# A change to a kernel

A Trainium2 kernel in raw Bass. Each change is traced through the code before it is run; then its result is given, and at the end why.

## The inputs

From the reference program:

~~~python
kernel_name = 'mk_gnn_preln_d4_gnn_r32_31c411'
~~~

The reference program's inputs, by name, type and shape:

~~~text
x: float32 [256, 512]
src: int32 [8192]
dst: int32 [8192]
edge_attr_20: float32 [8192, 20]
edge_attr_3: float32 [8192, 3]
edge_attr_64: float32 [8192, 64]
edge_type_8: int32 [8192]
edge_weight: float32 [8192]
L0_gnn_W: float32 [512, 512]
L0_gnn_b: float32 [512]
L1_gnn_W: float32 [512, 512]
L1_gnn_a_src: float32 [8, 64]
L1_gnn_a_dst: float32 [8, 64]
L1_gnn_et_emb: float32 [8, 8]
L1_gnn_ln_gamma: float32 [512]
L1_gnn_ln_beta: float32 [512]
L2_gnn_W_in2f_s: float32 [128, 128]
L2_gnn_W_in2f_v: float32 [128, 128]
L2_gnn_Wf1: float32 [20, 128]
L2_gnn_bf1: float32 [128]
L2_gnn_Wf2: float32 [128, 768]
L2_gnn_bf2: float32 [768]
L2_gnn_W1_s: float32 [256, 128]
L2_gnn_W1_v: float32 [256, 128]
L2_gnn_W2_s: float32 [128, 128]
L2_gnn_W2_v: float32 [128, 128]
L3_gnn_W1: float32 [1088, 512]
L3_gnn_b1: float32 [512]
L3_gnn_W2: float32 [512, 512]
L3_gnn_b2: float32 [512]
L3_gnn_W3: float32 [1024, 512]
L3_gnn_b3: float32 [512]
L3_gnn_W4: float32 [512, 512]
L3_gnn_b4: float32 [512]
L3_gnn_gamma: float32 [512]
L3_gnn_beta: float32 [512]
~~~

## The kernel

This version passes the check below. Parts that the changes do not touch are left out, as marked.

~~~python
from contextlib import ExitStack
import numpy as np
import concourse.bass as bass
from concourse import mybir
F32 = mybir.dt.float32
F32R = mybir.dt.float32r
BF16 = mybir.dt.bfloat16
I32 = mybir.dt.int32
U8 = mybir.dt.uint8
ALU = mybir.AluOpType
ACT = mybir.ActivationFunctionType
AX = mybir.AxisListType.X
P = 128
# ... lines 14 to 16 left out
C = 512
KC = C // P
T = E // P
G = 4
GE = G * P
NG = T // G
# ... lines 23 to 38 left out
KP = 8
KT = 10
FILTER_A = (0, 2, 3, 4, 6, 7, 8, 10, 12)
FILTER_R = (12, 15, 17, 20, 22, 25, 27, 30, 32)
def gnn_stack(nc, d, out, layers=4):
    with ExitStack() as ctx:
        sems = {}
        def sem(name):
            if name not in sems:
                sems[name] = ctx.enter_context(nc.semaphore(name))
            return sems[name]
        def sb(name, shape, dt=F32):
            return ctx.enter_context(nc.sbuf_tensor(name, shape, dt))
        def under(name, words, dt=BF16):
            with nc.sbuf_tensor(name, [P, words * (2 if dt == BF16 else 1)], dt) as t:
                return t
        PS = ctx.enter_context(nc.psum_tensor("PS", [P, 8 * BANK], F32))
        def bank(k, n=1):
            return PS[:, k * BANK:(k + n) * BANK]
        node_row = sb("node_row", [P, N])
        node_col = sb("node_col", [P, NH])
        ident = sb("ident", [P, P])
        src_row = sb("src_row", [P, E], U8)
        dst_row = sb("dst_row", [P, E], U8)
        src_col = sb("src_col", [P, T])
        dst_col = sb("dst_col", [P, T])
        idx_raw = sb("idx_raw", [P, 2, T], I32)
        idx_bytes = sb("idx_bytes", [P, 2, T], U8)
        rows8 = nc.dram_tensor("rows8", (2, E), U8, kind="Internal").ap()
        ew = sb("ew", [P, T])
# ... lines 69 to 75 stand in the diff
        mv = sb("mv", [P, NH, 2])
        mlog2 = sb("mlog2", [P, 1])
        a_col = sb("a_col", [P, 2, KC])
        l2_table = nc.dram_tensor("l2_filter_w", (T, P, C), F32, kind="Internal").ap()
        nt = sb("nt", [P, 2, NH, HD])
        rs = sb("rs", [P, 4, NH])
        ST_16 = under("ST_16", 2 * NH * GE)
        ST = sb("ST", [P, 2, NH, GE], F32R)
        DT_16 = under("DT_16", 2 * NH * GE)
        DT = sb("DT", [P, 2, NH, GE], F32R)
        EN_16 = under("EN_16", 2 * G * N)
        EN = sb("EN", [P, 2, G, N], F32R)
        TAB_16 = under("TAB_16", 4 * NH * C)
        TAB = sb("TAB", [P, 2, 2, NH, C], F32R)
        MSG_16 = under("MSG_16", 4 * 1024)
        MSG = sb("MSG", [P, 2, 2, 1024], F32R)
        HT_16 = under("HT_16", 4 * KC * GE)
        HT = sb("HT", [P, 2, 2, KC, GE], F32R)
        WF2_32 = under("WF2_32", 2 * C, F32)
        WF2 = sb("WF2", [P, 2, C], F32R)
        BF2 = sb("BF2", [P, C], F32R)
        W2S_16 = under("W2S_16", 2 * KC * C)
        W2S = sb("W2S", [P, 2, KC, C], F32R)
        B2 = sb("B2", [P, C])
        WEA = sb("WEA", [P, 2, C], F32R)
        EA_32 = under("EA_32", 2 * GE, F32)
        EA = sb("EA", [P, 2, GE], F32R)
        EB_16 = under("EB_16", 2 * GE)
        EB = sb("EB", [P, 2, GE], F32R)
# ... lines 105 to 124 left out
        block = ctx.enter_context(nc.Block())
        def u(off, *shape):
            n = int(np.prod(shape))
            a = U[:, off:off + n]
            if len(shape) == 2:
                a = a.rearrange("p (a b) -> p a b", a=shape[0])
            if len(shape) == 3:
                a = a.rearrange("p (a b c) -> p a b c", a=shape[0], b=shape[1])
            return a
        f = lambda ap: ap.bitcast(F32)
        def flat(t):
# ... lines 136 to 142 stand in the diff
        type_factor = EB_16[:].bitcast(F32)[:, 0:T * HD].rearrange("p (t h) -> p t h", t=T)
        SN16 = [t[:, 0:T // 2 * N].rearrange("p (t n) -> p t n", t=T // 2) for t in (TAB_16, W2S_16)]
        P24 = TAB_16[:, 4 * NH * C:4 * NH * C + 3 * T * HD].rearrange(
            "p (t w h) -> p t w h", t=T, w=3)
        hWs = [EN[:, k].rearrange("p g n -> p (g n)").rearrange("p (h c) -> p h c", h=NH) for k in range(2)]
        adjT = DT[:, 0].rearrange("p h e -> p (h e)")[:, 0:NH * N].rearrange("p (h n) -> p h n", h=NH)
        A_sd = u(3420, KC * 2 * HD)
        Wa = u(3484, KC, 2 * HD)
        src_neg = u(0, T)
        idx_runs = u(128, 2, T).bitcast(I32)
        dis = u(400, NH)
# ... lines 154 to 158 left out
        active = u(1024, T, HD)
        d_bits = u(1536, T * HD)
        d_bits2 = V[:, 3]
        w_bits = u(2048, T * HD)
        g_bits = u(2560, T * HD)
        g16 = u(3072, 256).bitcast(BF16).rearrange("p (t h) -> p t h", t=T)
        w16 = u(3328, 256).bitcast(BF16).rearrange("p (t h) -> p t h", t=T)
        masks = [t[:].rearrange("p (q e) -> p q e", q=NQ // 2) for t in (ST_16, DT_16)]
        digits = W2S_16[:].rearrange("p (q e) -> p q e", q=NQ)
        S_a, S_b = u(0, NH, NQ * HD), u(256, NH, NQ * HD)
        l1_m = u(0, 2, C)
# ... lines 170 to 176 stand in the diff
        l2_agg = u(0, NH, 8, F)
        aggT = WN[:].rearrange("p a b -> p (a b)").rearrange("p (a b) -> p a b", a=8)
        SV = u(2048, 4, N)
        s2 = u(3072, 2, N)
        agg3 = u(0, NH, C)
        h3T = WF2_32[:].rearrange("p (a b) -> p a b", a=KC)
        r_y, r_v, r_sq = u(3090, T), u(3090 + T, T), u(3090 + 2 * T, T, 3)
        uppers = lambda k: NQ if k else NQ // 2
# ... lines 185 to 191 stand in the diff
            return bank(5 + t % 2) if t < KT * G else bank(6)
        def filter_stage(t):
            if t < KP * G:
                return WN[:, t % 4], f"filter_out{t % 4}", t // 4
            n = t - KP * G
            return late[n % 4], f"filter_late{n % 4}", n // 4
        def loop_tile(t):
# ... lines 199 to 210 stand in the diff
        LAG = 5
        def l3_tile(g, m):
            n = g * G + m - LAG
            if isinstance(g, int) and not 0 <= n < T:
                return None
            return n, (m - LAG) % G
        def l3_units(g, steps, a):
            for m in range(steps):
                if a:
                    yield "a", g * G + m, m
                if l3_tile(g, m) is not None:
# ... lines 222 to 237 left out
        def load(eng, dst, src, name):
            eng.dma_start(dst, src).then_inc(sem("in_" + name), 16)
# ... lines 240 to 242 left out
        def _(sp):
            load(sp, X[:], d["x"], "x")
            load(sp, idx_raw[:], d["idx_cols"], "idx")
            load(sp, idx_runs, d["idx_rows"].rearrange("a (p c) -> p a c", p=P), "idx_runs")
            load(sp, WN[:], d["L0_WT"], "L0_W")
            load(sp, V[:, 0], row(d["L0_b"]), "L0_b")
            if layers > 2:
                load(sp, Yv[:], d["ea3"], "ea3")
            sp.wait_ge(sem("idx_bytes"), 1)
            sp.dma_start(rows8.rearrange("a (p c) -> p a c", p=P), idx_bytes[:]).then_inc(sem("rows8"), 16)
            load(sp, ew[:], d["ew"], "ew")
            if layers > 1:
                load(sp, a_col[:], d["a_cols"], "l1_vectors")
            if layers > 1:
                load(sp, emb[:], d["emb"], "l1_vectors")
            if layers > 1:
                load(sp, typ, d["types"], "types")
            if layers > 2:
                load(sp, Win[:], d["Win"], "l2_weights")
            if layers > 2:
                load(sp, Wf1[:], d["Wf1"], "l2_weights")
            if layers > 2:
                load(sp, bf1[:], d["bf1"], "l2_weights")
            if layers > 2:
                load(sp, W1sv[:], d["W1sv"], "l2_weights")
            if layers > 2:
                load(sp, W2sv[:], d["W2sv"], "l2_weights")
            if layers > 2:
                load(sp, raw_f[:, 0], d["Wf2"][:, 0:4 * F], "l2_filter")
                load(sp, raw_f[0:1, 1], d["bf2"][:, 0:4 * F], "l2_filter")
                load(sp, raw_f[32:33, 1], d["bf2"][:, 0:4 * F], "l2_filter")
            def rbf(g):
                if g >= 2:
                    sp.wait_ge(sem("f_h_ps"), g - 1)
                sp.dma_start(fT[:, g % 2], d["ea20T"][:, g * GE:(g + 1) * GE]).then_inc(sem(f"in_rbf{g % 2}"), 16)
            def filter_store(t):
                stage, name, _ = filter_stage(t)
                sp.wait_ge(sem("f_ev"), t + 1)
                sp.dma_start(l2_table[t], stage).then_inc(sem(name), 16)
            sp.wait_ge(sem("rows8"), 16)
            load(sp, dst_row[:], row(rows8[1]), "dst_row")
            load(sp, src_row[:], row(rows8[0]), "src_row")
            if layers > 1:
                load(sp, LW[:, 0:KC], d["L1_W"], "L1_Wn")
                load(sp, V[:, 1], row(d["L1_gamma"]), "l1_affine")
                load(sp, V[:, 2], row(d["L1_beta"]), "l1_affine")
                sp.wait_ge(sem("l0_count"), 1)
                load(sp, L1W, d["L1_WT"], "L1_W")
                sp.wait_ge(sem("f_split"), 2)
                rbf(0)
                rbf(1)
                rbf(2)
                rbf(3)
                for c in range(NCH):
                    for t in range(FILTER_A[c], FILTER_A[c + 1]):
                        filter_store(t)
                        if t % G == G - 1 and t // G + 4 < KP + 2:
                            rbf(t // G + 4)
                for t in range(FILTER_R[0], FILTER_R[-1]):
# ... lines 302 to 310 stand in the diff
                        sp.wait_ge(sem("l2_msg"), t - 3)
                    else:
                        sp.wait_ge(sem(f"filter_out{t}"), 16 * KP)
                    if t >= KP * G:
                        _, name, k = filter_stage(t)
                        sp.wait_ge(sem(name), 16 * (k + 1))
# ... lines 317 to 331 stand in the diff
            if layers > 3:
                sp.wait_ge(sem("l1_out"), 1)
                load(sp, V[:, 0], row(d["L3_b3"]), "l3_vectors")
                load(sp, V[:, 1], row(d["L3_b4"]), "l3_vectors")
                load(sp, V[:, 2], row(d["L3_gamma"]), "l3_vectors")
                load(sp, V[:, 3], row(d["L3_beta"]), "l3_vectors")
                sp.wait_ge(sem("l2_out"), 1)
                load(sp, WN[:], d["L3_W2"], "L3_W2")
                for r in range(2):
                    load(sp, u(0, 3, C)[64 * r:64 * r + 64, 0], d["W1c"], "l3_edge_weights")
                for r in (64, 96):
                    load(sp, u(0, 3, C)[r:r + 1, 1], d["L3_b1"], "l3_edge_weights")
                load(sp, B2[:], row(d["L3_b2"]), "l3_b2")
                def feats(g, wait):
                    if wait:
                        sp.wait_ge(sem("l3_ea"), g)
                    for r in range(2):
                        sp.dma_start(ea_raw[64 * r:64 * r + 64, :],
                                     d["ea64T"][:, bass.ds(g * GE, GE)]).then_inc(sem("in_ea"), 16)
                feats(0, False)
                for g in range(1, NG):
                    feats(g, True)
# ... lines 354 to 360 stand in the diff
        @block.gpsimd
        def _(pool):
            pool.iota(node_row[:], [[1, N]], base=0, channel_multiplier=0,
                      allow_small_or_imprecise_dtypes=True).then_inc(sem("iotas"), 1)
            pool.iota(node_col[:], [[P, NH]], base=0, channel_multiplier=1,
                      allow_small_or_imprecise_dtypes=True).then_inc(sem("iotas"), 1)
            pool.iota(part[:, 2:3].bitcast(I32), [[0, 1]], base=0, channel_multiplier=1).then_inc(sem("iotas"), 1)
            pool.iota(upper[:], [[1, NQ], [0, HD]], base=0, channel_multiplier=0,
                      allow_small_or_imprecise_dtypes=True).then_inc(sem("iotas"), 1)
            for a, v in ((ones, 1.0), (BF2, 0.0), (WEA, 0.0)):
                pool.memset(f(a[:]), v).then_inc(sem("fills"), 1)
            pool.memset(A_sd, 0.0).then_inc(sem("fills"), 1)
            def onehot_T(dst, row_, b, g):
                for h in range(NH):
# ... lines 375 to 384 stand in the diff
                        pool.wait_ge(sem("l1_hs_ps"), g * G - G)
                    onehot_T(ST, src_row, b, g).then_inc(sem("l1_st"), 1)
                pool.wait_ge(sem("in_dst_row"), 16)
                pool.wait_ge(sem("in_src_row"), 16)
                pool.wait_ge(sem("l1_mg_ps"), 1)
                for g in range(NG):
                    sources(g, g % 2, g >= 2)
            if layers > 2:
                def targets(g, b, wait):
                    if wait:
                        pool.wait_ge(sem("l2_g_ps"), g * G - G)
                    onehot_T(DT, dst_row, b, g).then_inc(sem("l2_onehots"), 1)
                def columns(g, b, wait):
                    if wait:
                        pool.wait_ge(sem("l2_scat"), g * G - G)
                    else:
                        pool.wait_ge(sem("l1_scat"), T - G + b * G)
                    for j in range(G):
                        t = g * G + j
                        last = pool.tensor_scalar(EN[:, b, j], node_row[:], src_col[:, t:t + 1], None, ALU.is_equal)
# ... lines 405 to 418 stand in the diff
        @block.scalar
        def _(act):
            chain = Chain(act, "act_chain")
            act.preload_act_table_set("natural_log_exp_and_others")
            def rsqrt_guess(tag, v, y):
                act.wait_ge(sem("rsqrt_v"), RSQRT.index(tag) + 1)
                chain(act.activation(y, v, ACT.Ln))
                act.activation(y, y, ACT.Exp, scale=-0.5).then_inc(sem("rsqrt_y"), 1)
            def norm(tag):
                rsqrt_guess(tag, rs[:, 0], rs[:, 1])
            def transposed(tag, k0, dst):
# ... lines 430 to 435 left out
            def sources(t0, t1):
                fl = lambda a: a.rearrange("p a b -> p (a b)")
                for t in range(t0, t1, G):
                    for j in range(t, t + G):
                        last = act.activation(fl(SN16[1][:, j:j + 1]), node_row16[:], ACT.Square,
                                              bias=src_neg[:, T // 2 + j:T // 2 + j + 1])
                    chain(last)
                    act.activation(fl(SN16[1][:, t:t + G]), fl(SN16[1][:, t:t + G]), ACT.Relu, bias=1.0,
                                   scale=-1.0).then_inc(sem("l0_sources"), 1)
            norm("n0")
            act.wait_ge(sem("src_neg"), 1)
            sources(0, G)
            transposed("n0", 3, hT)
            sources(G, 3 * G)
            if layers > 2:
                rsqrt_guess("r2", r_v, r_y)
            sources(3 * G, T // 2 - G)
            if layers > 2:
                act.wait_ge(sem("in_l2_filter"), 48)
                act.wait_ge(sem("fills"), 3)
                act.activation(WF2[:, 0], raw_f[:, 0], ACT.Copy)
# ... lines 457 to 474 stand in the diff
                if k:
                    act.wait_ge(sem(name), 16 * k)
                act.activation(stage, filter_bank(t), ACT.Copy, scale=ew[:, t:t + 1]).then_inc(sem("f_ev"), 1)
            if layers > 1:
                act.wait_ge(sem("l1_wa_ps"), 1)
                act.activation(Wa.rearrange("p a b -> p (a b)"), bank(2)[:, 64:128], ACT.Copy).then_inc(sem("l1_wa"), 1)
                norm("n1")
                act.preload_act_table_set("softplus")
                transposed("n1", 3, hT)
                act.wait_ge(sem("in_l2_weights"), 80)
                filter_soft(0)
                if layers > 2:
                    act.wait_ge(sem("in_ew"), 16)
                    filter_soft(1)
                    for t in range(KP * G):
# ... lines 490 to 494 left out
                        if t % G == G - 1 and t // G + 2 < KP:
                            filter_soft(t // G + 2)
# ... lines 497 to 499 left out
                act.preload_act_table_set("softplus")
                def onehots_E(g, b, free):
                    if free:
                        act.wait_ge(sem("l1_scat"), g * G - G)
                    act.activation(EN[:, b].rearrange("p a b -> p (a b)"),
                                   EN16[:, bass.ds(g * G, G)].rearrange("p a b -> p (a b)"),
                                   ACT.Copy).then_inc(sem("l1_en"), 1)
                def tile(t, q, free):
                    act.wait_ge(sem("l1_msg"), t + 1)
                    if free:
                        act.wait_ge(sem("l1_scat"), t - 1)
                    act.activation(MSG[:, q, 0, 0:C], l1_m[:, q], ACT.Copy).then_inc(sem("l1_hi"), 1)
# ... lines 512 to 518 stand in the diff
                onehots_E(0, 0, False)
                group(0, 0, True, False)
                group(0, 1, False, False)
                for i in range(1, NG // 2 - 1):
                    group(i, 0, False, False)
# ... lines 524 to 531 stand in the diff
                    filter_evict(t)
            if layers > 2:
                norm("n2")
                act.preload_act_table_set("softplus")
                for t in range(KP * G + G, KT * G):
                    filter_evict(t)
                for k in range(NH):
                    act.wait_ge(sem("turned_ps"), 2 * TURNS.index("n2") + k + 1)
                    act.activation(hT[:, :, k * P:(k + 1) * P], bank(3 + k).rearrange("p (a b) -> p a b", a=4),
                                   ACT.Copy).then_inc(sem("turned"), 1)
                for k in range(NH):
                    act.wait_ge(sem("l2_tab_ps"), k + 1)
# ... lines 544 to 554 left out
                    if free:
                        act.wait_ge(sem("l2_lo"), t - 1)
                    for k in range(3):
                        last = act.activation(l2_m[:, q, 2 + k], l2_m[:, q, 8], ACT.Copy,
                                              scale=Yv[:, bass.ds(t, 1), k])
                    last.then_inc(sem("l2_outer"), 1)
                def group(i, b, first, last):
                    g = i * 2 + b
                    for j in range(G):
                        t = g * G + j
                        start = first and b == 0
                        outer(t, j % 2, not (start and j < 2))
# ... lines 567 to 575 stand in the diff
                    group(i, 0, False, False)
                    group(i, 1, False, False)
                group(NG // 2 - 1, 0, False, False)
                group(NG // 2 - 1, 1, False, True)
                act.wait_ge(sem("l2_aggT_ps"), 1)
                for k in (0, 3):
                    act.activation(aggT[:, 2 * k:2 * k + 2].rearrange("p a b -> p (a b)"), bank(4 + k),
                                   ACT.Copy).then_inc(sem("l2_aggT_act"), 1)
                act.wait_ge(sem("l2_S_ps"), 1)
                act.activation(s2[:, 0], bank(4)[:, 0:N], ACT.Softplus).then_inc(sem("l2_S_ln"), 1)
                act.preload_act_table_set("natural_log_exp_and_others")
            if layers > 3:
# ... lines 588 to 594 left out
                def activated(kind, n, j, p):
                    y = l3_scratch(kind, n, j)
                    if kind == "a":
                        act.wait_ge(sem("l3a_ps"), n + 1)
                        hi, x = HT[:, p, 0, j], bank(j)
                        if n >= 2 * G:
                            act.wait_ge(sem("l3b_ps"), n - j - G)
                    else:
                        act.wait_ge(sem("l3b_x"), n + 1)
                        hi, x = MSG[:, j // 2, 0, j % 2 * C:(j % 2 + 1) * C], y
                        if n >= G:
                            act.wait_ge(sem("l3_scat"), n + 1 - G)
                    act.activation(hi, x, ACT.Mish).then_inc(sem(f"l3{kind}_hi"), 1)
# ... lines 608 to 615 left out
                for i in range(1, NG // 2):
                    body(i * 2, 0)
                    body(i * 2 + 1, 1)
                body(NG, 0, steps=LAG, a=False)
# ... lines 620 to 626 left out
        def _(pe):
# ... lines 628 to 641 left out
            def both(o, lhsT, hi, lo, start, stop, skip=False):
                pe.matmul(o, lhsT, hi, start=start, stop=False, skip_group_check=skip)
                return pe.matmul(o, lhsT, lo, start=False, stop=stop, skip_group_check=skip)
# ... lines 645 to 677 left out
            if layers > 1:
# ... lines 679 to 688 left out
                                      start=part + k == 0, stop=part + k == NH)
            m.then_inc(sem("l0_ps"), 1)
            if layers > 1:
                pe.wait_ge(sem("in_L1_Wn"), 16)
                pe.wait_ge(sem("l1_a"), 1)
                for k in range(KC):
                    for j in range(KC):
                        m = pe.matmul(bank(2)[:, 64 + k * 2 * HD:64 + (k + 1) * 2 * HD], LW[:, j, k * P:(k + 1) * P],
                                      A_sd[:, j * 2 * HD:(j + 1) * 2 * HD], start=j == 0, stop=j == KC - 1)
                m.then_inc(sem("l1_wa_ps"), 1)
            def filter_hidden(g):
# ... lines 700 to 707 stand in the diff
                hi, lo = filter_hid(g)
                if j == 0:
# ... lines 710 to 716 stand in the diff
                pe.matmul(o, hi[:, e], WF2[:, 0], start=True, stop=False)
                pe.matmul(o, hi[:, e], WF2[:, 1], start=False, stop=False)
                pe.matmul(o, lo[:, e], WF2[:, 0], start=False, stop=False)
                pe.matmul(o, ones[:], BF2[:], start=False, stop=True).then_inc(sem("f_w_ps"), 1)
            def filter_tiles(t0, t1):
                for t in range(t0, t1):
                    filter_tile(t)
                    if t % G == G - 1 and t // G + 2 < KP:
                        filter_hidden(t // G + 2)
            if layers > 1:
                transpose_nodes("n1", Hn, 3)
# ... lines 728 to 736 left out
                filter_hidden(0)
# ... lines 738 to 741 left out
                for c in range(NCH):
# ... lines 743 to 745 left out
                    for j in range(CE // P):
# ... lines 747 to 751 left out
                        for h in range(NH):
                            m = pe.matmul(o, DT16[h][:, t * P:(t + 1) * P], fl(NT[:, NH + h]),
# ... lines 754 to 761 left out
                    if c == 0:
                        filter_hidden(1)
# ... lines 764 to 773 left out
                def to_edges(out, table):
                    for t in range(T):
                        for h in range(NH):
                            m = pe.matmul(out(t), DT16[h][:, t * P:(t + 1) * P], table[:, h], start=h == 0, stop=h == 1)
# ... lines 778 to 787 left out
                to_edges(lambda t: spot((5, 6, 0, 1)[t // 16], t % 16),
                         MX[:].rearrange("p n a b -> p n (a b)")).then_inc(sem("l1_mg_ps"), 1)
# ... lines 790 to 797 left out
                pe.wait_ge(sem("f_ev"), KP * G)
# ... lines 799 to 814 left out
                                 MSG[:, j % 2, 1, 0:C], start, stop)
                    m.then_inc(sem("l1_scat"), 1)
                def group(i, b, first, last):
                    g = i * 2 + b
                    for j in range(G):
                        t = g * G + j
                        begin = first and b == 0
                        if j < G - 1:
                            gather(t + 1, b, j + 1, not (begin and j == 0))
                        elif not (last and b == 1):
                            pe.wait_ge(sem("l1_st"), g + 2)
# ... lines 826 to 831 stand in the diff
                    group(i, 0, False, False)
                    group(i, 1, False, False)
# ... lines 834 to 841 stand in the diff
                pe.wait_ge(sem("h_ready"), NORMS.index("n2") + 1)
                for h in range(NH):
                    for k in range(4):
                        src = Hn[:, h, 0:F] if k == 0 else Hn[:, h, F + k - 1:C:3]
                        m = pe.transpose(bank(3 + h)[:, k * P:(k + 1) * P], src, ident[:])
                    m.then_inc(sem("turned_ps"), 1)
                pe.wait_ge(sem("in_l2_weights"), 80)
                pe.wait_ge(sem("f_ev"), KT * G)
                for h in range(NH):
                    pe.wait_ge(sem("turned"), 2 * TURNS.index("n2") + h + 1)
                    for k in range(4):
# ... lines 853 to 870 left out
                        for c in range(2):
                            m = both(bank(2 * h + c), EN[:, b, j, h * P:(h + 1) * P],
                                     MSG[:, j % 2, 0, c * C:(c + 1) * C], MSG[:, j % 2, 1, c * C:(c + 1) * C],
                                     start, stop)
                    m.then_inc(sem("l2_scat"), 1)
                def group(i, b, first, last):
                    g = i * 2 + b
                    begin = first and b == 0
                    for j in range(G):
                        t = g * G + j
                        if t + 2 < T:
# ... lines 882 to 895 stand in the diff
                    group(i, 0, False, False)
                    group(i, 1, False, False)
                group(NG // 2 - 1, 0, False, False)
                group(NG // 2 - 1, 1, False, True)
                scatter(T - 1, NG - 1, 1, G - 1, False, True)
                for h in range(NH):
                    pe.wait_ge(sem("l2_agg"), h + 1)
                    for k in range(8):
                        m = pe.transpose(bank(4 + k // 2)[:, (k % 2) * N + h * P:(k % 2) * N + h * P + P],
                                         l2_agg[:, h, k], ident[:])
                m.then_inc(sem("l2_aggT_ps"), 1)
# ... lines 907 to 925 left out
            if layers > 3:
# ... lines 927 to 929 left out
                node_mm(5, h3T, LW).then_inc(sem("l3_tab_ps"), 1)
                node_mm(1, h3T, LW, w0=KC).then_inc(sem("l3_tab_ps"), 1)
# ... lines 932 to 945 left out
                def edge_hid(n, b, j):
# ... lines 947 to 950 left out
                    elif not (isinstance(n, int) and n < 2):
                        pe.wait_ge(sem("l3b_x"), n - 1)
                    o, s = l3_bank("b", n, j), slice(j * P, (j + 1) * P)
                    for c in range(KC):
                        pe.matmul(o, HT[:, b, 0, c, s], W2S[:, 0, c], start=c == 0, stop=False)
                        pe.matmul(o, HT[:, b, 0, c, s], W2S[:, 1, c], start=False, stop=False)
                        m = pe.matmul(o, HT[:, b, 1, c, s], W2S[:, 0, c], start=False, stop=c == KC - 1)
                    m.then_inc(sem("l3b_ps"), 1)
                def scatter(n, b, j):
                    pe.wait_ge(sem("l3b_lo"), n + 1)
                    first, last = isinstance(n, int) and n == 0, isinstance(n, int) and n == T - 1
                    for h in range(NH):
                        s = slice(j % 2 * C, (j % 2 + 1) * C)
                        m = both(bank(6 + h), EN[:, b, j, h * P:(h + 1) * P], MSG[:, j // 2, 0, s],
                                 MSG[:, j // 2, 1, s], first, last)
                    m.then_inc(sem("l3_scat"), 1)
                def body(g, b, steps=G, a=True):
                    for m in range(steps):
                        if m == LAG:
                            pe.wait_ge(sem("in_L3_W3"), 16)
                            pe.wait_ge(sem("l3b_x"), T - G)
                            for h in range(NH):
                                for k in range(KC):
                                    pe.matmul(bank(4 + h), h3T[:, k, h * P:(h + 1) * P], LW[:, k, :],
# ... lines 975 to 978 left out
                        if tile is not None:
                            edge_hid(tile[0], b if m < LAG - G else 1 - b, tile[1])
                        tile = l3_tile(g, m - 2)
                        if tile is not None:
# ... lines 983 to 988 left out
                for i in range(1, NG // 2):
                    body(i * 2, 0)
                    body(i * 2 + 1, 1)
                body(NG, 0, steps=LAG + 2, a=False)
# ... lines 993 to 1002 left out
                for h in range(NH):
                    for k in range(KC):
                        m = pe.matmul(bank(4 + h), hT[:, k, h * P:(h + 1) * P], LW[:, KC + k, :],
# ... lines 1006 to 1019 left out
        def _(dve):
            chain = Chain(dve, "dve_chain")
            tt, ts, stt, cp = dve.tensor_tensor, dve.tensor_scalar, dve.scalar_tensor_tensor, dve.tensor_copy
            def split(hi, lo, src):
                chain(cp(hi, src))
                return tt(lo, src, f(hi), ALU.subtract)
# ... lines 1026 to 1041 left out
            def relu_norm(tag):
                moments(tag, X)
                for h in range(NH):
                    last = ts(Hn[:, h], X[:, h], mv[:, h, 0:1], rs[:, 1, h:h + 1], ALU.subtract, ALU.mult)
                chain(last)
                ts(Hn[:], Hn[:], 0.0, None, ALU.max).then_inc(sem("h_ready"), 1)
            def affine_norm(tag, src, gamma, beta, counted=False):
                moments(tag, src, counted)
                for h in range(NH):
                    last = stt(src[:, h], src[:, h], mv[:, h, 0:1], gamma, ALU.subtract, ALU.mult)
# ... lines 1052 to 1056 left out
            def onehot_T(dst, row_, b, g):
                for h in range(NH):
                    last = ts(dst[:, b, h], row_[:, bass.ds(g * GE, GE)], node_col[:, h:h + 1], None, ALU.is_equal)
# ... lines 1060 to 1072 left out
            chain(dve.memset(mlog2[:], -LOG2))
# ... lines 1074 to 1089 left out
            if layers > 2:
# ... lines 1091 to 1095 left out
            if layers > 2:
# ... lines 1097 to 1110 left out
            if layers > 1:
# ... lines 1112 to 1127 left out
            for h in range(NH):
                last = stt(hWs[1][:, h], hW[:, h], dis[:, h:h + 1], f(hWs[0][:, h]), ALU.mult, ALU.subtract)
            last.then_inc(sem("l0_hW"), 1)
            if layers > 1:
# ... lines 1132 to 1147 left out
            if layers > 1:
                relu_norm("n1")
                dve.wait_ge(sem("f_split_hi"), 1)
                tt(WF2[:, 1], raw_f[:, 0], f(WF2[:, 0]), ALU.subtract).then_inc(sem("f_split"), 1)
                tt(BF2[32:33], raw_f[32:33, 1], f(BF2[32:33]), ALU.subtract).then_inc(sem("f_split"), 1)
                def filter_low(g):
                    hi, lo = filter_hid(g)
                    dve.wait_ge(sem("f_hi"), g + 1)
                    tt(lo, soft[g % 2], f(hi), ALU.subtract).then_inc(sem("f_lo"), 1)
                def onehots1(c):
                    b, e = c % 2, slice(c * CE, (c + 1) * CE)
                    for h in range(NH):
                        ts(DT16[h][:, e], dst_row[:, e], node_col[:, h:h + 1], None, ALU.is_equal)
# ... lines 1161 to 1172 left out
                def split3(dst, src, rest):
                    chain(cp(dst(0), src))
                    chain(tt(rest, src, dst(0), ALU.subtract))
                    chain(cp(dst(1), rest))
                    chain(tt(rest, rest, dst(1), ALU.subtract))
# ... lines 1178 to 1193 left out
                for c in range(NCH):
# ... lines 1195 to 1198 left out
                    if c in (1, 3, 5):
                        filter_low(c // 2)
# ... lines 1201 to 1223 left out
                for k in range(NDIG):
# ... lines 1225 to 1241 left out
                    elif k == 2:
# ... lines 1243 to 1246 left out
                    if k == 0:
                        filter_low(3)
                        dve.wait_ge(sem("l1_tab_hi"), NH)
                        for h in range(NH):
                            last = tt(TAB[:, 0, 1, h], bank(5 + h), f(TAB[:, 0, 0, h]), ALU.subtract)
                        last.then_inc(sem("l1_tab"), 1)
                    filter_low(k + 4)
# ... lines 1254 to 1270 left out
                dve.wait_ge(sem("l1_mg_ps"), 1)
# ... lines 1272 to 1276 left out
                tt(L[:], L[:], active, ALU.subtract).then_inc(sem("l1_shift"), 1)
# ... lines 1278 to 1284 left out
                    p = L[:, bass.ds(t, 1)].rearrange("p a b -> p (a b)").unsqueeze(2).to_broadcast([P, HD, C // HD])
                    tt(l1_m[:, q].rearrange("p (a b) -> p a b", a=HD), bank(4 + q).rearrange("p (a b) -> p a b", a=HD),
                       p, ALU.mult).then_inc(sem("l1_msg"), 1)
                def low(t, q):
                    dve.wait_ge(sem("l1_hi"), t + 1)
                    tt(MSG[:, q, 1, 0:C], l1_m[:, q], f(MSG[:, q, 0, 0:C]), ALU.subtract).then_inc(sem("l1_lo"), 1)
                def group(i, b, first, last):
                    g = i * 2 + b
                    begin = first and b == 0
                    for j in range(G):
                        t = g * G + j
# ... lines 1296 to 1301 stand in the diff
                    group(i, 0, False, False)
                    group(i, 1, False, False)
# ... lines 1304 to 1309 stand in the diff
                chain(dve.tensor_reduce(nt[:, 0], den, AX, ALU.add))
                chain(ts(nt[:, 0], nt[:, 0], 1e-10, None, ALU.add))
                chain(dve.reciprocal(nt[:, 0], nt[:, 0]))
                dve.wait_ge(sem("l1_scat"), T)
                for h in range(NH):
                    last = tt(l1_t[:, h].rearrange("p (a b) -> p a b", a=HD), bank(h).rearrange("p (a b) -> p a b", a=HD),
                              nt[:, 0, h].unsqueeze(2).to_broadcast([P, HD, C // HD]), ALU.mult)
                chain(last)
                chain(tt(l1_t, l1_t, Hn[:], ALU.add))
                dve.wait_ge(sem("in_l1_affine"), 32)
                affine_norm("n1o", l1_t, V[:, 1], V[:, 2]).then_inc(sem("x_done"), 1)
                dve.wait_ge(sem("x_done"), 2)
                ts(rs[:, 3], rs[:, 0], 0.0, None, ALU.mult).then_inc(sem("l1_out"), 1)
            if layers > 2:
                relu_norm("n2")
                for h in range(NH):
                    dve.wait_ge(sem("l2_tab"), h + 1)
                    last = stt(TAB[:, 0, 1, h], bank(5 + h), float(1.0 / np.sqrt(F)), f(TAB[:, 0, 0, h]),
                               ALU.mult, ALU.subtract)
# ... lines 1329 to 1346 left out
                def low(t, q):
                    dve.wait_ge(sem("l2_hi"), t + 1)
                    tt(MSG[:, q, 1], l2_m[:, q, 0:8].rearrange("p a b -> p (a b)"), f(MSG[:, q, 0]),
                       ALU.subtract).then_inc(sem("l2_lo"), 1)
                def group(i, b, first, last):
                    g = i * 2 + b
                    begin = first and b == 0
# ... lines 1354 to 1360 left out
                for i in range(1, NG // 2 - 1):
                    group(i, 0, False, False)
                    group(i, 1, False, False)
                group(NG // 2 - 1, 0, False, False)
                group(NG // 2 - 1, 1, False, True)
# ... lines 1366 to 1390 left out
            if layers > 3:
                relu_norm("n3")
                dve.wait_ge(sem("in_L3_W2"), 16)
                split(W2S[:, 0], W2S[:, 1], WN[:]).then_inc(sem("l3_w2split"), 1)
# ... lines 1395 to 1397 left out
                chain(tt(WEA[0:64, 1], raw[0:64, 0], f(WEA[0:64, 0]), ALU.subtract))
                chain(cp(WEA[64:65, 1], raw[64:65, 1]))
                chain(cp(WEA[96:97, 1], raw[96:97, 1]))
                chain(tt(WEA[96:97, 1], raw[96:97, 1], f(WEA[96:97, 1]), ALU.subtract))
                def features(g, b):
# ... lines 1403 to 1405 left out
                    tt(EA[64:P, b], ea_raw[64:P], f(EA[64:P, b]), ALU.subtract)
# ... lines 1407 to 1422 left out
                for w in range(2):
                    for h in range(NH):
                        dve.wait_ge(sem("l3_tab_hi"), w * NH + h + 1)
                        last = tt(TAB[:, w, 1, h], bank((5, 1)[w] + h), f(TAB[:, w, 0, h]), ALU.subtract)
                last.then_inc(sem("l3_ready"), 1)
                def low(kind, n, j, p):
                    if kind == "a":
                        hi, lo = HT[:, p, 0, j], HT[:, p, 1, j]
                    else:
                        c = slice(j % 2 * C, (j % 2 + 1) * C)
                        hi, lo = MSG[:, j // 2, 0, c], MSG[:, j // 2, 1, c]
                    dve.wait_ge(sem(f"l3{kind}_hi"), n + 1)
                    dve.wait_ge(sem(f"l3{kind}_y"), n + 1)
                    tt(lo, l3_scratch(kind, n, j), f(hi), ALU.subtract).then_inc(sem(f"l3{kind}_lo"), 1)
# ... lines 1437 to 1456 left out
                for i in range(1, NG // 2 - 1):
                    body(i * 2, 0)
                    body(i * 2 + 1, 1)
                body(NG - 2, 0)
                body(NG - 1, 1, nxt=False)
                low("b", T - 1 - LAG, (-1 - LAG) % G, 0)
                for kind, n, j in l3_units(NG, LAG, False):
# ... lines 1464 to 1472 left out
                def bias(h):
# ... lines 1474 to 1478 left out
                bias(0)
                bias(1)
# ... lines 1481 to 1488 left out
_INS = {
# ... lines 1490 to 1512 left out
    "L3_W1ab": lambda a: a["L3_gnn_W1"][0:2 * C].reshape(2 * KC, P, C).transpose(1, 0, 2),
# ... lines 1514 to 1517 left out
    "L3_W3": lambda a: a["L3_gnn_W3"].reshape(2 * KC, P, C).transpose(1, 0, 2),
# ... lines 1519 to 1538 left out
~~~

## The check

Each version is built for the chip and then run in the instruction-level simulator with its race detector on. The run must end, and the outputs must be finite and agree with the reference within bounds. A version can fail by a data race, a semaphore race, a deadlock, NaN or inf, wrong values, a read of memory that it has not written, or a refusal by the build. The simulator fills memory that was never written with NaN and refuses most reads of bytes that still belong to an earlier tile.

## Change 1, to the kernel above

~~~diff
--- before.py
+++ after.py
@@ -69,7 +69,9 @@
         X = sb("X", [P, NH, C])
         Hn = sb("Hn", [P, NH, C])
         WN = sb("WN", [P, KC, C])
-        LW = sb("LW", [P, 8, C])
+        LW_32 = under("LW_32", 8 * C, F32)
+        HID = sb("HID", [P, 4, 2, GE], F32R)
+        LW = LW_32[:].rearrange("p (k c) -> p k c", k=8)
         V = sb("V", [P, 4, C])
         U = sb("U", [P, 3584])
         stats = sb("stats", [P, NH, 6])
@@ -136,7 +138,7 @@
             names = "abcd"[:len(t.shape) - 1]
             return t[:].rearrange(f"p {' '.join(names)} -> p ({' '.join(names)})")
         EN16 = HT_16[:].rearrange("p (t n) -> p t n", t=T)
-        DT16 = [MSG_16, flat(LW).bitcast(BF16)]
+        DT16 = [MSG_16, LW_32[:].bitcast(BF16)]
         ST16 = ST_16[:].rearrange("p (s h e) -> p s h e", s=2, h=NH)
         type_1h = EB_16[:].bitcast(F32)[:, 0:E // NQ]
         type_emb = EB_16[:].bitcast(F32)[:, E // NQ:E // NQ + NQ * HD].rearrange("p (a b) -> p a b", a=NQ)
@@ -170,7 +172,7 @@
         l2_m = u(0, 2, 9, F)
         l2_w = [WN[:, k].rearrange("p (a b) -> p a b", a=4) for k in range(4)]
         soft = [TAB_16[:].bitcast(F32)[:, 3072 + k * C:3072 + (k + 1) * C] for k in range(2)]
-        late = [W2S_16[:].bitcast(F32)[:, k * C:(k + 1) * C] for k in range(4)]
+        late = [HT_16[:].bitcast(F32)[:, k * C:(k + 1) * C] for k in range(4)]
         L1W = W2S_16[:].bitcast(F32)[:, 0:KC * C].rearrange("p (k c) -> p k c", k=KC)
         UA = [u(0, 2, C), u(1024, 2, C)]
         l3_buf = {"a": [u(m * GE, GE) for m in range(G)], "b": [u(2048 + k * C, C) for k in range(2)]}
@@ -185,7 +187,9 @@
         def filter_hid(g):
             if g < KP:
                 return [EN[:, g % 2, 2 * k:2 * k + 2].rearrange("p a b -> p (a b)") for k in range(2)]
-            return [HT[:, g % 2, k, 0] for k in range(2)]
+            if g < KP + 4:
+                return [HID[:, g - KP, k] for k in range(2)]
+            return [W2S[:, (g - KP - 4) // 2, (g - KP) % 2 * 2 + k] for k in range(2)]
         def filter_bank(t):
             if t < KP * G:
                 return bank(3 + t % 2)
@@ -199,12 +203,15 @@
             n = (t - 1) // 2
             return KT * G + n if t > 0 and t % 2 and n < T - KT * G else None
         def loop_group(t):
-            g = KT + (t + 4) // 8
-            return g if t % 8 == 4 and g < NG else None
+            return KP + t // 8 if t % 8 == 4 else None
+        def soft_step(t):
+            return (KP + (t - 6) // 8, (t - 6) % 8) if t >= 6 and (t - 6) % 8 < 3 else None
+        def low_group(t):
+            return KP + t // 8 - 1 if t % 8 == 1 and t > 8 else None
         def l2_bank(t):
             return bank((4, 5, 7)[t % 3])
         def hidden_bank(g):
-            return bank(7) if g < KT else bank(6)
+            return bank(7)
         RSQRT = ("n0", "r2", "deg", "n1", "n1o", "n2", "n3", "n3o")
         NORMS = ("n0", "n1", "n2", "n3")
         TURNS = ("n0", "n1", "n2", "n3", "n3a", "n3u")
@@ -302,9 +309,6 @@
                     filter_store(t)
                     if t % G == G - 1 and t // G + 4 < KP + 2:
                         rbf(t // G + 4)
-            if layers > 3:
-                sp.wait_ge(sem("l1_mg_ps"), 1)
-                load(sp, LW[:], d["L3_W1ab"], "L3_W1ab")
             if layers > 2:
                 def filter_load(t):
                     if t >= 4:
@@ -317,15 +321,16 @@
                     sp.dma_start(WN[:, t % 4], l2_table[t]).then_inc(sem(f"in_filter{t % 4}"), 16)
                 for t in range(4):
                     filter_load(t)
-                rbf(KT)
-                rbf(KT + 1)
+                for g in range(KP + 2, NG):
+                    rbf(g)
                 for t in range(KP * G, KT * G):
                     filter_store(t)
                 for t in range(T):
                     if t >= 4:
                         filter_load(t)
-                    if t % 8 == 0 and KT + 2 + t // 8 < NG:
-                        rbf(KT + 2 + t // 8)
+                    if t == T // 2 and layers > 3:
+                        sp.wait_ge(sem("f_w_ps"), (KP + 4) * G)
+                        load(sp, LW, d["L3_W1ab"], "L3_W1ab")
                     late = loop_tile(t - 5)
                     if late is not None:
                         filter_store(late)
@@ -354,7 +359,7 @@
                 sp.wait_ge(sem("l3_w2split"), 1)
                 load(sp, WN[:], d["L3_W4"], "L3_W4")
                 sp.wait_ge(sem("l3_tab_ps"), 2)
-                load(sp, LW[:], d["L3_W3"], "L3_W3")
+                load(sp, LW, d["L3_W3"], "L3_W3")
             sp.wait_ge(sem("x_done"), layers)
             sp.dma_start(out, X[:]).then_inc(sem("out"), 16)
             sp.wait_ge(sem("out"), 16)
@@ -375,10 +380,6 @@
                     last = pool.tensor_scalar(dst[:, b, h], row_[:, g * GE:(g + 1) * GE], node_col[:, h:h + 1], None,
                                               ALU.is_equal)
                 return last
-            def filter_low(g):
-                hi, lo = filter_hid(g)
-                pool.wait_ge(sem("f_hi"), g + 1)
-                pool.tensor_tensor(lo, soft[g % 2], f(hi), ALU.subtract).then_inc(sem("f_lo"), 1)
             if layers > 1:
                 def sources(g, b, wait):
                     if wait:
@@ -405,14 +406,7 @@
                     last.then_inc(sem("l2_en"), 1)
                 for g in range(NG):
                     targets(g, g % 2, g >= 2)
-                    if g == 0:
-                        for late_g in range(KP, KT):
-                            filter_low(late_g)
                     columns(g, g % 2, g >= 2)
-                    if g == 1:
-                        filter_low(KT)
-                    elif g % 2 == 0 and g and KT + g // 2 < NG:
-                        filter_low(KT + g // 2)
             if layers > 3:
                 pool.wait_ge(sem("l1_mg_ps"), 1)
                 pool.memset(f(EB[:]), 1.0).then_inc(sem("l3_eb"), 1)
@@ -457,18 +451,24 @@
                 act.activation(BF2[0:1], raw_f[0:1, 1], ACT.Copy)
                 act.activation(BF2[32:33], raw_f[32:33, 1], ACT.Copy).then_inc(sem("f_split_hi"), 1)
             rsqrt_guess("deg", rs[:, 0], rs[:, 1])
-            def filter_soft(g):
-                hi, _ = filter_hid(g)
+            def filter_softplus(g):
                 act.wait_ge(sem("f_h_ps"), g + 1)
                 if g >= 2:
                     act.wait_ge(sem("f_lo"), g - 1)
                 act.activation(soft[g % 2], hidden_bank(g), ACT.Softplus, bias=bf1[:, 0:1]).then_inc(sem("f_y"), 1)
+            def filter_shift(g):
                 act.wait_ge(sem("f_y"), g + 1)
-                if g >= 2:
+                act.activation(soft[g % 2], soft[g % 2], ACT.Identity, bias=mlog2[:, 0:1]).then_inc(sem("f_ssp"), 1)
+            def filter_high(g):
+                hi, _ = filter_hid(g)
+                if 2 <= g < KP:
                     act.wait_ge(sem("f_w_ps"), (g - 1) * G)
-                act.activation(soft[g % 2], soft[g % 2], ACT.Identity, bias=mlog2[:, 0:1]).then_inc(sem("f_ssp"), 1)
                 act.wait_ge(sem("f_ssp"), g + 1)
                 act.activation(hi, soft[g % 2], ACT.Copy).then_inc(sem("f_hi"), 1)
+            def filter_soft(g):
+                filter_softplus(g)
+                filter_shift(g)
+                filter_high(g)
             def filter_evict(t):
                 stage, name, k = filter_stage(t)
                 act.wait_ge(sem("f_w_ps"), t + 1)
@@ -512,7 +512,10 @@
                 def group(i, b, first, last):
                     g = i * 2 + b
                     for j in range(G):
-                        tile(g * G + j, j % 2, not (first and b == 0 and j < 2))
+                        t = g * G + j
+                        tile(t, j % 2, not (first and b == 0 and j < 2))
+                        if soft_step(t) is not None:
+                            (filter_softplus, filter_shift, filter_high)[soft_step(t)[1]](soft_step(t)[0])
                         if j == 1 and not (last and b == 1):
                             onehots_E(g + 1, 1 - b, not (first and b == 0))
                 act.wait_ge(sem("l1_mg_ps"), 1)
@@ -524,8 +527,8 @@
                     group(i, 1, False, False)
                 group(NG // 2 - 1, 0, False, False)
                 group(NG // 2 - 1, 1, False, True)
-                for g in range(KP, KT):
-                    filter_soft(g)
+                for step in (filter_shift, filter_high):
+                    step(NG - 1)
                 act.preload_act_table_set("natural_log_exp_and_others")
                 norm("n1o")
                 for t in range(KP * G, KP * G + G):
@@ -567,9 +570,6 @@
                         high(t, j % 2, not (start and j < 2))
                         if loop_tile(t - 1) is not None:
                             filter_evict(loop_tile(t - 1))
-                        if loop_group(t) is not None:
-                            filter_soft(loop_group(t))
-                filter_soft(KT)
                 group(0, 0, True, False)
                 group(0, 1, False, False)
                 for i in range(1, NG // 2 - 1):
@@ -700,8 +700,6 @@
                 pe.wait_ge(sem(f"in_rbf{g % 2}"), 16 * (g // 2 + 1))
                 if g:
                     pe.wait_ge(sem("f_y"), g)
-                if g > KT:
-                    pe.wait_ge(sem("f_ev"), loop_tile(8 * (g - KT) - 5) + 1)
                 pe.matmul(hidden_bank(g), Wf1[:], fT[:, g % 2], start=True, stop=True).then_inc(sem("f_h_ps"), 1)
             def filter_tile(t):
                 g, j = divmod(t, G)
@@ -710,7 +708,6 @@
                     pe.wait_ge(sem("f_lo"), g + 1)
                 if t >= KT * G:
                     pe.wait_ge(sem("f_ev"), t)
-                    pe.wait_ge(sem("f_y"), min(NG, KT + 1 + (2 * (t - KT * G) + 5) // 8))
                 elif t >= 2:
                     pe.wait_ge(sem("f_ev"), t - 1)
                 o, e = filter_bank(t), slice(j * P, (j + 1) * P)
@@ -826,6 +823,8 @@
                             gather(t + 1, 1 - b, 0, True)
                         if not (begin and j == 0):
                             scatter(t - 1, g if j else g - 1, b if j else 1 - b, (j - 1) % G, begin and j == 1, False)
+                        if loop_group(t) is not None:
+                            filter_hidden(loop_group(t))
                 group(0, 0, True, False)
                 group(0, 1, False, False)
                 for i in range(1, NG // 2 - 1):
@@ -834,8 +833,6 @@
                 group(NG // 2 - 1, 0, False, False)
                 group(NG // 2 - 1, 1, False, True)
                 scatter(T - 1, NG - 1, 1, G - 1, False, True)
-                for g in range(KP, KT):
-                    filter_hidden(g)
                 for t in range(KP * G, KT * G):
                     filter_tile(t)
             if layers > 2:
@@ -882,14 +879,11 @@
                             gather(t + 2)
                         if not (begin and j == 0):
                             scatter(t - 1, g if j else g - 1, b if j else 1 - b, (j - 1) % G, begin and j == 1, False)
-                        if loop_group(t) is not None:
-                            filter_hidden(loop_group(t))
                         if loop_tile(t) is not None:
                             filter_tile(loop_tile(t))
                 pe.wait_ge(sem("l2_ready"), 1)
                 gather(0)
                 gather(1)
-                filter_hidden(KT)
                 group(0, 0, True, False)
                 group(0, 1, False, False)
                 for i in range(1, NG // 2 - 1):
@@ -1296,6 +1290,8 @@
                         message(t, b, j, not (begin and j < 2))
                         if not (begin and j == 0):
                             low(t - 1, (j - 1) % 2)
+                        if low_group(t) is not None:
+                            filter_low(low_group(t))
                 group(0, 0, True, False)
                 group(0, 1, False, False)
                 for i in range(1, NG // 2 - 1):
@@ -1304,6 +1300,7 @@
                 group(NG // 2 - 1, 0, False, False)
                 group(NG // 2 - 1, 1, False, True)
                 low(T - 1, 1)
+                filter_low(NG - 1)
                 dve.wait_ge(sem("l1_den"), 1)
                 den = bank(2, NH).rearrange("p (n w) -> p n w", n=NH)[:, :, 0:3 * HD].rearrange(
                     "p n (w h) -> p n h w", w=3)
~~~

### Trace

1. The diff, in order.
 - `LW` becomes a view of `LW_32`; the new `HID` [P,4,2,GE] lies over it through `under`.
 - `DT16[1]` is taken from `LW_32`.
 - `late` moves from `W2S_16` to `HT_16`.
 - `filter_hid` for g >= 8 uses `HID`, then `W2S`.
 - `loop_group` is redefined, `soft_step` and `low_group` are new, and `hidden_bank` is always bank 7.
 - SP: the `L3_W1ab` load moves into the layer-2 loop, and rbf 10..15 are issued before it.
 - Pool: `filter_low` and its calls go.
 - ACT: `filter_soft` is split in three, called in the layer-1 loop, with a tail after it; the layer-2 calls go.
 - PE: `filter_hidden` moves into the layer-1 loop, and two waits go.
 - DVE: `filter_low` is called in the layer-1 loop, with a tail.

2. Sizes. `A_sd` at 3420 holds KC*2*HD words and `Wa` starts at 3484, so with KC = 4 HD is 8. `d_bits = u(1536, T * HD)` is followed by `w_bits` at 2048, and `g16` holds 512 bf16 as (t h), so T*HD = 512 and T = 64, NG = 16. `(5, 6, 0, 1)[t // 16]` agrees. `HID` is 4*2*512*4 = 16384 bytes, and `LW_32` is 8*512*4 = 16384 bytes, so the space does not grow. Indices: g = 8..11 give `HID` 0..3; g = 12..15 give `W2S[:, 0..1]` with columns 0..3. All are in bounds.

3. Does `HID` overwrite `DT16[1]` while PE reads it? The last printed reader is `to_edges`, which ends with `.then_inc(sem("l1_mg_ps"), 1)`; ACT does `act.wait_ge(sem("l1_mg_ps"), 1)` before the loop. In the other direction, SP loads `LW` after `sp.wait_ge(sem("f_w_ps"), (KP + 4) * G)` = 48, that is, after tiles 0..47, the last readers of groups 8..11. Tile 47 has n = 7 and is issued at layer-2 step 15, well before anything that SP holds back at its step 32. Both directions close.

4. Does `late` in `HT_16` meet `EN16`, which fills it? `onehots_E` reads the last group within the layer-1 loop on ACT, and its increments of `l1_en` feed the scatters. `filter_evict(32)` comes after `norm("n1o")`, which needs `rsqrt_v` from DVE after `dve.wait_ge(sem("l1_scat"), T)`. The former reader is finished. In layer 3 `HT` is written after all late stores, because every `filter_load` of t >= 32 waits for its store's semaphore.

5. SP order. `filter_load(0..3)` keep `filter_out{t}` >= 128, so dropping the wait on `l1_mg_ps` costs `WN` nothing in the printed lines. `rbf(10)` waits for `f_h_ps` >= 9, met by hidden 8 at PE step 4; `rbf(15)` waits for 14, hidden 13 at step 44. Hidden 14 and 15 need rbf 14 and 15, which wait for hidden 12 and 13. No cycle.

6. Bank 7 in the layer-1 loop. Scatter uses banks 0 and 1, gather 4 and 5, den 2 and 3. Each `filter_hidden(g)` waits for `f_y` >= g, so the prior softplus has read the bank. With hidden out of layer 2, the removed `f_ev` and `f_y` waits protected a sharing of bank 6 that no longer exists.

7. DVE. `low_group`: t = 9 gives 8, t = 57 gives 14, and the tail gives 15. ACT's high for 8 is at t = 8 and for 14 at t = 56, one step before. `filter_low` waits for `f_hi` >= g+1, so the counts match, and f_lo reaches 16 from DVE alone.

8. ACT steps, run by hand. `soft_step(t)` returns `(KP + (t - 6) // 8, (t - 6) % 8)` when the remainder is below 3.
 - t = 6, 7, 8: (8,0), (8,1), (8,2), that is softplus, shift, high.
 - t = 38, 39, 40: group 12, all three.
 - t = 62: 56//8 = 7, remainder 0, softplus of 15.
 - t = 63: 57//8 = 7, remainder 1, `filter_shift(15)`.
 The high for 15 would be at t = 64, outside the loop. The tail is `for step in (filter_shift, filter_high): step(NG - 1)`. Is group 15 shifted twice? The last call `group(NG // 2 - 1, 1, False, True)` does reach t = 63, since g = 15 and j = 3, and the `soft_step` call has no condition on `last`. So shift(15) is issued at t = 63 and again in the tail.

9. What orders the two shifts? Each does `act.wait_ge(sem("f_y"), g + 1)`, which is 16 and was met by softplus of 15 before the first shift. Each reads and writes `soft[1]` in place and increments `f_ssp`. At t = 63 nothing follows the first shift on ACT (`onehots_E` needs j == 1), so the second is its direct neighbour. It does not wait for `f_ssp` >= 16. ACT's queue is FIFO in issue, but the Trainium skill's VectorE page reports a ScalarE accumulator output read stale by the next operation without a semaphore, and treats same-engine read-after-write as needing one. The kernel puts `chain(...)` or a wait between such pairs, as between Ln and Exp in `rsqrt_guess`. Here the read-after-write and the write-after-write on `soft[1]` are unordered.

10. The next instruction, `filter_high(15)`, waits for `f_ssp` >= 16. The count is 15 after groups 0..14 and 16 after the first shift; the second makes 17. The wait is therefore met by the first shift, and the copy to `hi` may read `soft[1]` while the second shift writes it. DVE's `filter_low(15)` waits only for `f_hi`. Nothing printed closes either pair on ACT, the two shifts or the second shift and the copy.

11. If these accesses happened to serialise, group 15 would carry ssp minus log 2 once more, in filter rows of tiles 60..63, so the values would be wrong as well. The extra `f_ssp` count blocks nobody, so no hang is expected.

12. Ranking: the unordered pair on `soft[1]` is issued in every run, at the end of layer 1 and before any output is compared. The wrong values of step 11 come later. The other moved buffers closed. The forecast is a data race reported on `soft[1]` between the shift at t = 63 and the shift in the tail.

Verdict before the run: it fails with a data race (chance of passing: 4 in 100).

### Result

The version failed with a data race.

~~~text
RaceCondition: Single-core race (core 0)
READ(TAB_16) without proper synchronization with prior op WRITE(TAB_16) which is Activation instruction #214, but this READ is only synchronized with Activation instructions through #212.
Prior Instruction I-1169 : ACT Activation wait:S[f_y]>=16 out=[dt.float32@TAB_16_set+3584:[[4096, 128], [1, 512]]] in=[dt.float32@TAB_16_set+3584:[[4096, 128], [1, 512]], dt.float32@mlog2_set:[[1, 128], [1, 1]], 1, 0] func=ActivationFunctionType.Identity  update:S[f_ssp]++1
Current Instruction I-1171 : ACT Activation wait:S[f_y]>=16 out=[dt.float32@TAB_16_set+3584:[[4096, 128], [1, 512]]] in=[dt.float32@TAB_16_set+3584:[[4096, 128], [1, 512]], dt.float32@mlog2_set:[[1, 128], [1, 1]], 1, 0] func=ActivationFunctionType.Identity  update:S[f_ssp]++1
~~~

## Trying a fix

Steps 8 and 9 found it: the message's I-1169 is `filter_shift(15)` at t = 63 and I-1171 the tail's repeat, both waiting for `f_y` >= 16 on `TAB_16` word 3584, `soft[1]`. The repair must issue that shift once, leaving only `filter_high(NG - 1)` for the tail.

~~~diff
--- before.py
+++ after.py
@@ -528,6 +528,5 @@
                 group(NG // 2 - 1, 0, False, False)
                 group(NG // 2 - 1, 1, False, True)
-                for step in (filter_shift, filter_high):
-                    step(NG - 1)
+                filter_high(NG - 1)
                 act.preload_act_table_set("natural_log_exp_and_others")
                 norm("n1o")
~~~

Each group now has one softplus, one shift and one high, so `f_ssp` ends at 16 and the wait of `filter_high(15)` counts its own shift; `filter_low(15)` then brings `f_lo` to 16. No space changes. The risk is a second fault in the moved buffers: `late` over `HT_16`, `HID` over `LW_32`, or `W2S` for groups 12 to 15, whose other users are partly left out. The printed orders close, so passing is likely. Chance of passing: 83 in 100.

The patched version passed the check.

The patched version passed: the repeated shift was the only fault the check found. `f_ssp` now ends at 16; `f_lo` did so before the patch too. It was not run on a chip. The patch cures the fault, adds no wait and gives up no part of the change. The DVE tail needs no mending: `low_group(63)` is None, so `filter_low(15)` is issued once. The pass covers the moved buffers in the simulator, whose left-out users the forecast could not check.

## Why change 1 failed

The deciding rule is the message's: an ACT access to bytes that an earlier ACT instruction wrote needs a wait that covers that write, or an explicit drain; queue order is not enough. The kernel follows it with `chain` and with the `f_ssp` wait in `filter_high`. Before the change `filter_soft` issued the three stages once per group, and each waited for the count of the stage before it.

A chip would be harmed too, by the code: even in order, a second shift adds `mlog2` twice for group 15, the filter rows of tiles 60 to 63 (not run). The Trainium skill's VectorE page reports stale same-engine reads after a write, one with a ScalarE accumulator output; no chip run of this pair is shown here.

The trace in hindsight. The forecast was right. Step 8 decided it, by running `soft_step` up to t = 63 and finding the shift repeated in the tail; step 9 then found that the repeat does not wait on `f_ssp`. Both hold against the message. Step 4, on `l1_en` feeding the scatters, and step 7, on DVE's earlier groups, rest partly on left-out lines. The second danger named, the copy in step 10 meeting the extra shift, is absent from the patched version, as is the double subtraction of step 11. Step 12 says that the other moved buffers closed, but no step traced the other users of `W2S`, which now holds groups 12 to 15; that part was unsupported. The passing run settles for the simulator that `W2S` closes, as do the moved buffers of steps 3 to 6.

To carry over. When work is spread over loop steps with a tail for the remainder, run the step function to the last trip and check that the tail starts at the first stage not yet issued; a repeated in-place stage can race with its first issue and also apply its arithmetic twice.
